# A change to a kernel

A Trainium2 kernel in Tile for eight cores. Each change is traced through the code before it is run; then its result is given, and at the end why.

## The inputs

From the reference program:

~~~python
kernel_name = 'mk_seq_preln_d2_jaxref_r8_7f50ee'
~~~

The reference program's inputs, by name, type and shape, before any split over the cores:

~~~text
L0_attn_x: bfloat16 [2, 512, 256]
L0_attn_Wq: bfloat16 [256, 256]
L0_attn_bq: bfloat16 [256]
L0_attn_Wk: bfloat16 [256, 256]
L0_attn_bk: bfloat16 [256]
L0_attn_Wv: bfloat16 [256, 256]
L0_attn_bv: bfloat16 [256]
L0_attn_Wo: bfloat16 [256, 256]
L0_attn_bo: bfloat16 [256]
L0_ffn_gate_w: bfloat16 [8, 256]
L0_ffn_w_gate: bfloat16 [8, 256, 176]
L0_ffn_w_up: bfloat16 [8, 256, 176]
L0_ffn_w_down: bfloat16 [8, 176, 256]
L0_ffn_sw_gate: bfloat16 [256, 704]
L0_ffn_sw_up: bfloat16 [256, 704]
L0_ffn_sw_down: bfloat16 [704, 256]
L0_ffn_shared_gate_w: bfloat16 [256, 1]
L1_attn_Wqkv: bfloat16 [256, 768]
L1_attn_bqkv: bfloat16 [768]
L1_attn_Wout: bfloat16 [256, 256]
L1_attn_bout: bfloat16 [256]
L1_attn_slopes: bfloat16 [16]
L1_ffn_router_w: bfloat16 [256, 8]
L1_ffn_gate_w: bfloat16 [8, 256, 512]
L1_ffn_up_w: bfloat16 [8, 256, 512]
L1_ffn_down_w: bfloat16 [8, 512, 256]
~~~

## The kernel

This version passes the check below. Parts that the changes do not touch are left out, as marked.

~~~python
import concourse.bass as bass
import concourse.tile as tile
from concourse import mybir
F32 = mybir.dt.float32
F16 = mybir.dt.float16
BF = mybir.dt.bfloat16
I32 = mybir.dt.int32
U32 = mybir.dt.uint32
ACT = mybir.ActivationFunctionType
OP = mybir.AluOpType
X = mybir.AxisListType.X
GROUPS = [list(range(8))]
EPS = 1e-5
LO, HI = 1e-26, 1e37
CAP = 48
def input_shard_spec():
    return {"L0_attn_x": ("core_a", None, None)}
def kernel(tc, ins, outs):
    nc = tc.nc
    with (
        tc.sbuf_pool(name="sb", bufs=1) as sb,
        tc.sbuf_pool(name="wk", bufs=3) as wk,
        tc.psum_pool(name="ps", bufs=2) as ps,
        nc.allow_low_precision("fp16 activations"),
        nc.allow_non_contiguous_dma("small strided loads"),
    ):
        body = Body(tc, nc, sb, wk, ps, ins, outs)
        with tc.manual_schedule():
            body.run()
class Body:
    def __init__(self, tc, nc, sb, wk, ps, ins, outs):
        self.tc, self.nc, self.sb, self.wk, self.ps, self.ins, self.outs = tc, nc, sb, wk, ps, ins, outs
        self.n = 0
        self.tiles = {}
    def t(self, shape, dt, name):
        if name not in self.tiles:
            self.tiles[name] = self.sb.tile(shape, dt, name=name, tag=name)
        return self.tiles[name]
    def w(self, shape, dt, tag, bufs=None):
        self.n += 1
        return self.wk.tile(shape, dt, name=f"{tag}_{self.n}", tag=tag, bufs=bufs)
    def bank(self, shape=(128, 4, 128), dt=F32):
        self.n += 1
        return self.ps.tile(list(shape), dt, name=f"bk_{self.n}", tag="bk", bufs=4)
    def one(self, shape=(128, 512), dt=F32):
        self.n += 1
        return self.ps.tile(list(shape), dt, name=f"one_{self.n}", tag="one", bufs=2)
    def misc(self, shape=(128, 512), dt=F32):
        self.n += 1
        return self.ps.tile(list(shape), dt, name=f"misc_{self.n}", tag="misc", bufs=2)
    def memz(self, eng, t, shape_f32):
        eng.memset(t, 0.0)
    def warm(self, n, cols=512, pool=None):
        if not n:
            return
        p = (pool or self.misc)([128, 512])
        for _ in range(n):
            self.nc.tensor.matmul(p[:, 0:cols], lhsT=self.junk[:, 0:128], rhs=self.junk[:, 0:cols], start=True, stop=True)
    def ln_stat(self, px, act=False, first=False):
        nc = self.nc
        st = self.w([128, 6], F32, "bnst", 2)
        if first:
            nc.scalar.activation(out=self.acc[:], in_=px[:], func=ACT.Copy)
        nc.vector.bn_stats(out=st[:], in_=px[:])
        if not first:
            nc.scalar.activation(out=self.acc[:], in_=px[:], func=ACT.Copy)
        mv = self.w([128, 2], F32, "bnmv", 2)
        nc.vector.bn_aggr(out=mv[:], in_=st[:])
        ve = self.ve = self.w([128, 1], F32, "bnve", 2)
        rs = self.w([128, 1], F32, "bnrs", 2)
        if act:
            nc.vector.tensor_scalar_add(ve[:], mv[:, 1:2], EPS)
            lv = self.w([128, 1], F32, "bnlv", 2)
            nc.scalar.activation(out=lv[:], in_=ve[:], func=ACT.Ln)
            nc.scalar.activation(out=rs[:], in_=lv[:], func=ACT.Exp, scale=-0.5)
        else:
            nc.vector.tensor_scalar_add(ve[:], mv[:, 1:2], EPS)
            nc.gpsimd.tensor_tensor(out=rs[:], in0=ve[:], in1=self.mhalf[:, 0:1], op=OP.pow)
        return mv, rs
    def ln_T(self, name, mv, rs, dve=False):
        nc = self.nc
        xn, hT, lT, pt = [], [], [], []
        for k in range(2):
            xn.append(self.t([128, 128], F32, f"xn{name}{k}"))
            nc.vector.tensor_scalar(
                out=xn[k][:], in0=self.acc[:, k * 128:(k + 1) * 128], scalar1=mv[:, 0:1], scalar2=rs[:], op0=OP.subtract, op1=OP.mult
            )
            pt.append(self.misc([128, 128], F32))
            nc.tensor.transpose(pt[k][:], xn[k][:], self.id32[:])
            hT.append(self.t([128, 128], F16, f"hT{name}{k}"))
        for k in range(2):
            if dve:
                nc.vector.tensor_copy(out=hT[k][:], in_=pt[k][:])
            else:
                nc.scalar.activation(out=hT[k][:], in_=pt[k][:], func=ACT.Copy)
        for k in range(2):
            lT.append(self.t([128, 128], F16, f"lT{name}{k}"))
            nc.vector.tensor_tensor(out=lT[k][:], in0=pt[k][:], in1=hT[k][:], op=OP.subtract)
        return hT, lT, xn
    def router(self, n, hT, lT, wr):
        pr = self.misc([128, n])
        for i, x in enumerate((hT, lT)):
            for k in range(2):
                self.nc.tensor.matmul(pr[:], lhsT=x[k][:], rhs=wr[:, k, :], start=(i + k == 0), stop=(i + k == 2))
        return pr
    def run(self):
        nc, tc, ins, t = self.nc, self.tc, self.ins, self.t
# ... lines 108 to 114 left out
        def load_nat(eng, k):
            wnat[k] = t([128, 2, 256], BF, "nat" + k)
            eng.dma_start(out=wnat[k][:], in_=ins["L0_attn_" + k].rearrange("(o p) c -> p o c", p=128))
        load_nat(nc.sync, "Wk")
        load_nat(nc.scalar, "Wq")
        load_nat(nc.sync, "Wv")
        brow = t([4, 128], BF, "brow")
# ... lines 122 to 143 left out
        nc.gpsimd.memset(self.mhalf[:], -0.5)
        nc.gpsimd.affine_select(out=id32[:], in_=id32[:], pattern=[[1, 128]], compare_op=OP.is_equal, fill=0.0, base=0, channel_multiplier=-1)
        wT = {}
        idb = t([128, 128], BF, "idb")
        idh = self.idh = t([128, 128], F16, "idh")
# ... lines 149 to 169 left out
        def stat(i):
            nc.vector.bn_stats(out=bst[:, i, :], in_=xt[:, i, :])
        def aggr(i):
            nc.vector.bn_aggr(out=bmv[:, i, :], in_=bst[:, i, :])
        def rstd(a):
            nc.vector.tensor_scalar_add(bve[:, a:a + 2], bmv[:, a:a + 2, 1], EPS)
            nc.scalar.activation(out=bve[:, a:a + 2], in_=bve[:, a:a + 2], func=ACT.Ln)
            nc.scalar.activation(out=brs[:, a:a + 2], in_=bve[:, a:a + 2], func=ACT.Exp, scale=-0.5)
        def norm(i):
            nc.vector.tensor_scalar(
                out=xh[:, i, :], in0=xt[:, i, :], scalar1=bmv[:, i, 0:1], scalar2=brs[:, i:i + 1], op0=OP.subtract, op1=OP.mult
            )
# ... lines 182 to 188 left out
        nc.gpsimd.tensor_scalar(out=dif[:], in0=dif[:], scalar1=0.0, scalar2=-1.0, op0=OP.max, op1=OP.mult)
        darg = t([128, 16, 64], F32, "darg")
        dmat = t([128, 16, 64], F16, "dmat")
        def dargs(q):
            nc.gpsimd.tensor_tensor(
                out=darg[:, 8 * q:8 * q + 8], in0=dif[:].unsqueeze(1).to_broadcast([128, 8, 64]),
                in1=slf[:, 8 * q:8 * q + 8].unsqueeze(2).to_broadcast([128, 8, 64]), op=OP.mult,
            )
        def dexp(q):
            nc.scalar.activation(out=dmat[:, 8 * q:8 * q + 8], in_=darg[:, 8 * q:8 * q + 8], func=ACT.Exp)
        dargs(0)
        self.warm(101, 40)
        own_pe = nc.tensor.partition_id() & 3
        def wtrans(k, pt):
            for o in range(2):
                for c in range(2):
                    nc.tensor.transpose(pt[:, c, o, :], wnat[k][:, o, c * 128:(c + 1) * 128], idb[:])
            return pt
        stat(0), stat(1), aggr(0), aggr(1), rstd(0)
        stat(2), stat(3), aggr(2), aggr(3), rstd(2)
        for k in ("Wk", "Wq"):
            pt = wtrans(k, self.one([128, 2, 2, 128], BF))
            wT[k] = t([128, 2, 256], BF, "T" + k)
            nc.scalar.activation(out=wT[k][:], in_=pt[:].rearrange("p c o q -> p c (o q)"), func=ACT.Copy, scale=0.25 if k == "Wq" else 1.0)
        norm(0), norm(1), norm(2), norm(3)
        pxt = [self.misc([128, 2, 256], F16) for _ in range(2)]
        def xtr(i):
            for k in range(2):
                nc.tensor.transpose(pxt[i // 2][:, k, i % 2 * 128:i % 2 * 128 + 128], xh[:, i, k * 128:(k + 1) * 128], idh[:])
        xtr(0), xtr(1)
        nc.scalar.activation(out=xT[:, :, 0:256], in_=pxt[0][:], func=ACT.Copy)
        xtr(2), xtr(3)
        nc.vector.tensor_copy(out=xT[:, :, 256:512], in_=pxt[1][:])
        bpt = self.bank([128, 4], BF)
        nc.tensor.transpose(bpt[:], brow[:], idb[0:4, 0:4])
        ptv = wtrans("Wv", self.bank([128, 2, 2, 128], BF))
        bkc = t([128, 2], F32, "bkc")
        nc.vector.tensor_copy(out=bkc[:], in_=bpt[:, 2:4])
        bqc = t([128, 2], F32, "bqc")
        nc.vector.tensor_scalar_mul(bqc[:], bpt[:, 0:2], 0.25)
        WvT = t([128, 2, 256], BF, "WvT")
        nc.vector.tensor_copy(out=WvT[:], in_=ptv[:].rearrange("p c o q -> p c (o q)"))
        xo = t([128, 256], BF, "xo")
        nc.sync.dma_start(out=xo[:], in_=x[0, bass.ds(own_sp * 128, 128), :])
        load_nat(nc.sync, "Wo")
        grow = t([16, 256], BF, "grow")
        nc.gpsimd.memset(grow[:], 0.0)
        def row(nm, off, n):
            r = t([128, n], BF, "row" + nm + str(off))
            nc.sync.dma_start(out=r[:], in_=ins[nm][off:off + n].partition_broadcast(128))
            return r
# ... lines 240 to 272 left out
        nc.sync.dma_start(out=wout[:], in_=ins["L1_attn_Wout"].rearrange("(k p) c -> p k c", p=128))
        r1b = t([128, 2, 8], BF, "r1b")
        nc.sync.dma_start(out=r1b[:], in_=ins["L1_ffn_router_w"].rearrange("(k p) e -> p k e", p=128))
        boutr = row("L1_attn_bout", 0, 256)
        wg1, wu1, wd1 = [], [], []
        for e in range(8):
            wg1.append(t([128, 2, 512], BF, f"wg1_{e}"))
            wu1.append(t([128, 2, 512], BF, f"wu1_{e}"))
            wd1.append(t([128, 4, 256], BF, f"wd1_{e}"))
        def load1(e):
            nc.sync.dma_start(out=wg1[e][:], in_=ins["L1_ffn_gate_w"][e].rearrange("(k p) i -> p k i", p=128))
            nc.sync.dma_start(out=wu1[e][:], in_=ins["L1_ffn_up_w"][e].rearrange("(k p) i -> p k i", p=128))
            nc.sync.dma_start(out=wd1[e][:], in_=ins["L1_ffn_down_w"][e].rearrange("(c p) h -> p c h", p=128))
        EARLY = 5
        for e in range(EARLY):
            load1(e)
        KT = [t([128, 2, 256], F16, f"KT{i}") for i in range(2)]
        qz = t([128, 2, 8, 128], F16, "qz")
        pqs = {}
        def kproj(g, i):
            pk = self.bank([128, 256])
            for c in range(2):
                nc.tensor.matmul(
                    pk[:], lhsT=wT["Wk"][:, c, g * 128:(g + 1) * 128], rhs=xT[:, c, i * 256:i * 256 + 256], start=(c == 0), stop=(c == 1)
                )
            return pk
        def qproj(g):
            pqs[g] = self.misc([128, 1, 128])
            for c in range(2):
                nc.tensor.matmul(
                    pqs[g][:, 0, :], lhsT=wT["Wq"][:, c, g * 128:(g + 1) * 128], rhs=xT[:, c, bass.ds(own_pe * 128, 128)],
                    start=(c == 0), stop=(c == 1),
                )
        def zq(u, a=0, b=4):
            g, o = u // 2, u % 2 * 4
            nc.vector.scalar_tensor_tensor(
                out=qz[:, g, o + a:o + b, :], in0=pqs[g][:].to_broadcast([128, b - a, 128]), scalar=bqc[:, g:g + 1],
                in1=mask[:, o + a:o + b].unsqueeze(2).to_broadcast([128, b - a, 128]), op0=OP.add, op1=OP.mult,
            )
        def vproj(a):
            pv = self.one([128, 2, 256])
            for i in (a, a + 1):
                for c in range(2):
                    nc.tensor.matmul(pv[:, i - a, :], lhsT=xT[:, c, i * 128:(i + 1) * 128], rhs=WvT[:, c, :], start=(c == 0), stop=(c == 1))
            nc.vector.tensor_copy(out=vaug[:, a:a + 2, :, 0:16], in_=pv[:].rearrange("p t (h d) -> p t h d", h=16))
        pTs = {}
        def ST(u, kc):
            st = self.bank()
            g, o = u // 2, u % 2 * 4
            nc.tensor.matmul(
                st[:].rearrange("p j i -> p (j i)"), lhsT=KT[kc // 2][:, g, kc % 2 * 128:kc % 2 * 128 + 128],
                rhs=qz[:, g, o:o + 4, :].rearrange("p j i -> p (j i)"), start=True, stop=True,
            )
            pTs[u, kc] = self.w([128, 4, 128], BF, "pT", 8)
            nc.scalar.activation(out=pTs[u, kc][:], in_=st[:], func=ACT.Exp)
        def PV(u, kc):
            for j in range(4):
                h = 4 * u + j
                nc.tensor.matmul(
                    po[:, h, :], lhsT=pTs[u, kc][:, j, :], rhs=vaug[:, kc, h, :],
                    start=(u == 0 and kc == 0 and j == 0), stop=(kc == 3), skip_group_check=True,
                )
        rec = t([128, 16], F32, "rec")
        ctxh = t([128, 16, 16], F16, "ctxh")
        am = t([128, 4], F32, "am")
        mn = t([128, 4], F32, "mn")
        def ctx(a, b):
            nc.vector.reciprocal(out=rec[:, a:b], in_=po[:, a:b, 16])
            nc.vector.tensor_tensor(
                out=ctxh[:, a:b, :], in0=po[:, a:b, 0:16], in1=rec[:, a:b].unsqueeze(2).to_broadcast([128, b - a, 16]), op=OP.mult
            )
        def rng(a, b, i):
            nc.vector.tensor_reduce(out=am[:, i:i + 1], in_=po[:, a:b, :], axis=mybir.AxisListType.XY, op=OP.max, apply_absolute_value=True)
            nc.vector.tensor_reduce(out=mn[:, i:i + 1], in_=po[:, a:b, 16], axis=X, op=OP.min)
        qproj(0)
        zq(0)
        pk = kproj(0, 0)
        nc.scalar.activation(out=KT[0][:, 0, :], in_=pk[:], func=ACT.Identity, bias=bkc[:, 0:1])
        pk = kproj(0, 1)
        nc.scalar.activation(out=KT[1][:, 0, :], in_=pk[:], func=ACT.Identity, bias=bkc[:, 0:1])
        qproj(1)
        zq(1)
        ST(0, 0), ST(0, 1), ST(0, 2), ST(0, 3)
        for i in range(2):
            pk = kproj(1, i)
            nc.vector.tensor_scalar(out=KT[i][:, 1, :], in0=pk[:], scalar1=bkc[:, 1:2], scalar2=None, op0=OP.add)
        vproj(0)
        zq(2)
        po = self.misc([128, 16, 17])
        iot = t([128, 8], F32, "iot")
        nc.gpsimd.iota(iot[:], pattern=[[1, 8]], base=0, channel_multiplier=0, allow_small_or_imprecise_dtypes=True)
        pos = t([128, 2], F32, "pos")
        nc.gpsimd.iota(pos[:, 0:1], pattern=[[0, 1]], base=-128, channel_multiplier=1, allow_small_or_imprecise_dtypes=True)
        ineg = t([128, 128], F32, "ineg")
        nc.gpsimd.iota(ineg[:], pattern=[[-1, 128]], base=0, channel_multiplier=0, allow_small_or_imprecise_dtypes=True)
        kdec = t([128, 16], F32, "kdec")
        nc.gpsimd.tensor_tensor(out=kdec[:], in0=slf[:], in1=pos[:, 0:1].to_broadcast([128, 16]), op=OP.mult)
        kdecA = t([64, 16], F32, "kdecA")
        nc.gpsimd.tensor_scalar(out=pos[:, 1:2], in0=pos[:, 0:1], scalar1=64.0, scalar2=None, op0=OP.add)
        nc.gpsimd.tensor_tensor(out=kdecA[:], in0=slf[0:64], in1=pos[0:64, 1:2].to_broadcast([64, 16]), op=OP.mult)
        age = t([128, 4, 3], F32, "age")
        nc.gpsimd.iota(age[:], pattern=[[128, 4], [-128, 3]], base=-128, channel_multiplier=0, allow_small_or_imprecise_dtypes=True)
        val = t([128, 4, 3], F32, "val")
        nc.gpsimd.tensor_scalar(out=val[:], in0=age[:], scalar1=0.0, scalar2=None, op0=OP.is_ge)
        nc.gpsimd.tensor_scalar(out=age[:], in0=age[:], scalar1=0.0, scalar2=-1.0, op0=OP.max, op1=OP.mult)
        slm = t([128, 2, 8], F32, "slm")
        nc.gpsimd.tensor_tensor(out=slm[:], in0=slf[:].rearrange("p (g j) -> p g j", g=2), in1=mask[:].unsqueeze(1).to_broadcast([128, 2, 8]), op=OP.mult)
# ... lines 380 to 397 left out
        dq = dqa
        lt = t([128, 128], F16, "lt")
        nc.gpsimd.memset(lt[:], 1.0)
        nc.gpsimd.affine_select(out=lt[:], in_=lt[:], pattern=[[1, 128]], compare_op=OP.is_ge, fill=0.0, base=-1, channel_multiplier=-1)
        ig = t([128, 8, 64], F16, "ig")
        nc.gpsimd.iota(ig[:], pattern=[[64, 8], [1, 64]], base=0, channel_multiplier=0, allow_small_or_imprecise_dtypes=True)
        nc.gpsimd.affine_select(out=ig[:], in_=ig[:], pattern=[[0, 8], [-1, 64]], compare_op=OP.is_ge, fill=-5.0, base=CAP - 1, channel_multiplier=0)
        base8 = t([1, 8], F16, "base8")
        nc.gpsimd.iota(base8[:], pattern=[[64, 8]], base=0, channel_multiplier=0, allow_small_or_imprecise_dtypes=True)
        col1 = t([128, 1], F16, "col1")
        nc.gpsimd.memset(col1[:], 1.0)
        hS = [t([128, 2, 4, 64], BF, f"hS{g}") for g in range(4)]
        for g in range(4):
            nc.gpsimd.memset(hS[g][:, :, :, CAP:64], 0.0)
        selc = t([128, 8], F16, "selc")
        nc.gpsimd.tensor_tensor(out=selc[:], in0=idh[:, 0:8], in1=idh[:, 32:40], op=OP.add)
        selm = t([128, 8, 64], F16, "selm")
        nc.gpsimd.tensor_copy(out=selm[:], in_=selc[:].unsqueeze(2).to_broadcast([128, 8, 64]))
        cat = t([128, 128], F16, "cat")
        nc.gpsimd.memset(cat[:].bitcast(F32), 0.0)
        ST(1, 0), ST(1, 1)
        vproj(2)
        zq(3)
        PV(0, 0), ST(1, 2), PV(0, 1), ST(1, 3), ST(2, 0), PV(0, 2), PV(0, 3)
        ST(2, 1), PV(1, 0), PV(1, 1), ST(2, 2), PV(1, 2), PV(1, 3), ST(2, 3)
        ctx(0, 8)
        rng(0, 8, 0)
        ptw = self.one([128, 2, 2, 128], BF)
        for o in range(2):
            for c in range(2):
                nc.tensor.transpose(ptw[:, c, o, :], wnat["Wo"][:, o, c * 128:(c + 1) * 128], idb[:])
        WoT = t([128, 2, 256], BF, "WoT")
        nc.vector.tensor_copy(out=WoT[:], in_=ptw[:].rearrange("p c o q -> p c (o q)"))
        pg = self.one([128, 2, 16], BF)
        for k in range(2):
            nc.tensor.transpose(pg[:, k, :], grow[:, k * 128:(k + 1) * 128], idb[0:16, 0:16])
        bvT = t([128, 2], F16, "bvT")
        nc.vector.tensor_copy(out=bvT[:], in_=pg[:, 0:2, 9])
        wr0 = t([128, 2, 16], BF, "wr0")
        nc.vector.tensor_copy(out=wr0[:], in_=pg[:, 0:2, :])
        px = self.one([128, 256])
        cT = t([128, 2, 128], F16, "cT")
        cf = ctxh[:].rearrange("p h d -> p (h d)")
        def octxT(k):
            pc = self.misc([128, 128], F16)
            nc.tensor.transpose(pc[:], cf[:, k * 128:(k + 1) * 128], idh[:])
            nc.vector.tensor_copy(out=cT[:, k, :], in_=pc[:])
        def oproj(k):
            nc.tensor.matmul(px[:], lhsT=cT[:, k, :], rhs=WoT[:, k, :], start=False, stop=(k == 1))
        def obias():
            nc.tensor.matmul(px[:], lhsT=idb[:], rhs=xo[:], start=True, stop=False)
            nc.tensor.matmul(px[:], lhsT=ones[:], rhs=bor[:], start=False, stop=False)
            for k in range(2):
                nc.tensor.matmul(px[:], lhsT=bvT[:, k:k + 1].to_broadcast([128, 128]), rhs=WoT[:, k, :], start=False, stop=False)
        acc = self.acc = t([128, 256], F32, "acc")
        ST(3, 0), PV(2, 0), PV(2, 1)
        octxT(0)
        ST(3, 1), PV(2, 2), PV(2, 3), ST(3, 2), ST(3, 3)
        ctx(8, 12)
        rng(8, 12, 1)
# ... lines 458 to 460 left out
        c32 = t([128, 768], F32, "c32")
        def colsum(i):
            cs = slice(384 * i, 384 * i + 384)
            pc = self.bank([128, 384])
            for k in range(2):
                nc.tensor.matmul(pc[:], lhsT=selw[:], rhs=wqkv[:, k, cs], start=(k == 0), stop=False)
            nc.tensor.matmul(pc[:], lhsT=idh[:], rhs=bqkv[:, cs], start=False, stop=True)
            return lambda: nc.scalar.activation(out=c32[:, cs], in_=pc[:], func=ACT.Copy)
        evac0 = colsum(0)
        rng(12, 16, 2)
        octxT(1)
        self.warm(1, 256)
        oproj(1)
        fin = t([128, 3], F32, "fin")
        nc.vector.tensor_scalar(out=fin[:], in0=am[:, 0:3], scalar1=HI, scalar2=None, op0=OP.is_le)
        fin2 = t([128, 3], F32, "fin2")
        nc.vector.scalar_tensor_tensor(out=fin2[:], in0=mn[:, 0:3], scalar=LO, in1=fin[:], op0=OP.is_ge, op1=OP.mult)
        for q in range(2):
            dexp(q)
        nc.scalar.activation(out=kdec[:], in_=kdec[:], func=ACT.Exp)
        nc.scalar.activation(out=kdecA[:], in_=kdecA[:], func=ACT.Exp)
        nc.scalar.activation(out=coef[:], in_=coef[:], func=ACT.Exp)
        nc.scalar.activation(out=dq[:], in_=dqa[:], func=ACT.Exp)
        evac0()
        mv, rs = self.ln_stat(px, act=True)
        pf = self.misc([1, 1])
        for i in range(3):
            nc.tensor.matmul(pf[:], lhsT=fin2[:, i:i + 1], rhs=one1[:], start=(i == 0), stop=(i == 2))
        colsum(1)()
        self.warm(2)
        flag = t([1, 1], I32, "flag")
        nc.vector.tensor_scalar(out=flag[:], in0=pf[:], scalar1=383.5, scalar2=None, op0=OP.is_lt)
        def attention_max():
            nonlocal po
            po = self.misc([128, 16, 17])
            mx = t([128, 16], F32, "mx")
            for h in range(16):
                g, j = h // 8, h % 8
                st = self.bank([128, 512])
                for i in range(2):
                    nc.tensor.matmul(st[:, i * 256:i * 256 + 256], lhsT=qz[:, g, j, :], rhs=KT[i][:, g, :], start=True, stop=True)
                nc.vector.tensor_reduce(out=mx[:, h:h + 1], in_=st[:], axis=X, op=OP.max, negate=True)
                P = self.w([128, 4, 128], BF, "pT", 8)
                nc.scalar.activation(out=P[:].rearrange("p k i -> p (k i)"), in_=st[:], func=ACT.Exp, bias=mx[:, h:h + 1])
                pp = self.one([128, 4, 128], BF)
                for kc in range(4):
                    nc.tensor.transpose(pp[:, kc, :], P[:, kc, :], idb[:])
                PT = self.w([128, 4, 128], BF, "pT", 8)
                nc.vector.tensor_copy(out=PT[:], in_=pp[:])
                for kc in range(4):
                    nc.tensor.matmul(po[:, h, :], lhsT=PT[:, kc, :], rhs=vaug[:, kc, h, :], start=(kc == 0), stop=(kc == 3))
            ctx(0, 16)
            obias()
            for k in range(2):
                octxT(k), oproj(k)
        with tc.If(nc.values_load(flag[:], min_val=0, max_val=1) != 0):
            attention_max()
            mv2, rs2 = self.ln_stat(px)
            nc.vector.tensor_copy(out=mv[:], in_=mv2[:])
            nc.vector.tensor_copy(out=rs[:], in_=rs2[:])
        nc.scalar.activation(out=scr[:], in_=scr[:], func=ACT.Silu)
        self.warm(1)
        hT, lT, _ = self.ln_T("0", mv, rs, dve=True)
        wm = []
        for nm, wt in (("wgm", wg0), ("wum", wu0)):
            m = t([128, 2, 8, 64], BF, nm)
            nc.gpsimd.memset(m[:, :, :, 48:64], 0.0)
            for k in range(2):
                nc.gpsimd.tensor_copy(out=m[:, k, :, 0:48], in_=wt[:, k, :, 128:176])
            wm.append(m)
        def gu(u, mid=None):
            pu = []
            sl = None
            for q in range(2):
                pu.append(self.bank([128, 3, 128]))
                for c in range(3):
                    for k in range(2):
                        if u < 4:
                            w = (wg0, wu0)[q][:, k, 2 * u + c, 0:128] if c < 2 else wm[q][:, k, 2 * u:2 * u + 2, :].rearrange("p o m -> p (o m)")
                        else:
                            o = (u - 4) * 384 + c * 128
                            w = (sg0, su0)[q][:, k, o:o + 128]
# ... lines 543 to 548 left out
            return pu[1], sl
        def hid(pu, sl, cw=None):
            if cw is not None:
                sc = self.w([128, 3, 128], F32, "sc0")
                nc.vector.tensor_tensor(out=sc[:], in0=cw[:], in1=sl[:], op=OP.mult)
                sl = sc
            h = self.w([128, 3, 128], F16, "h0")
            nc.vector.tensor_tensor(out=h[:], in0=pu[:], in1=sl[:], op=OP.mult)
            return h
        def cweights(u):
            pc = self.misc([128, 3, 128])
            for c in range(3):
                nc.tensor.matmul(pc[:, c, :], lhsT=selc[:, 2 * u + c:2 * u + c + 1].to_broadcast([128, 128]) if c < 2 else selm[:, 2 * u:2 * u + 2, :].rearrange("p o m -> p (o m)"), rhs=catT[:], start=True, stop=True)
            return pc
        pd = self.one([128, 256])
        psd = self.one([128, 256])
        def down(u, h):
            for c in range(3):
                if u < 4:
                    w = wdm[:, 2 * u + c, :] if c < 2 else wdr[:, u, :]
                    nc.tensor.matmul(pd[:], lhsT=h[:, c, :], rhs=w, start=(u + c == 0), stop=(u == 3 and c == 2))
                else:
                    nc.tensor.matmul(psd[:], lhsT=h[:, c, :], rhs=sd0[:, 3 * (u - 4) + c, :], start=(u == 4 and c == 0), stop=(u == 5 and c == 2))
        prs = []
# ... lines 573 to 582 left out
        sgt = t([128, 2], F32, "sgt")
        nc.scalar.activation(out=sgt[:], in_=dsg[:], func=ACT.Tanh, scale=0.5)
        tif = t([128, 8], F32, "tif0")
        nc.vector.tensor_copy(out=tif[:], in_=tix[:])
# ... lines 587 to 590 left out
        nc.vector.tensor_scalar(out=w2[:], in0=sgt[:, 0:1], scalar1=-0.5, scalar2=0.5, op0=OP.mult, op1=OP.add)
        nc.vector.tensor_scalar(out=cat[:, 0:8], in0=iot[:], scalar1=tif[:, 0:1], scalar2=sg[:, 0:1], op0=OP.is_equal, op1=OP.mult)
        nc.vector.tensor_scalar(out=cat[:, 32:40], in0=iot[:], scalar1=tif[:, 1:2], scalar2=w2[:], op0=OP.is_equal, op1=OP.mult)
        g0 = gu(0)
        down(4, h4)
# ... lines 596 to 640 left out
        with tc.collective(replica_groups=GROUPS, shared_outs=[Ua[:]], sems=1) as cc:
# ... lines 642 to 650 left out
            mv, rs = self.ln_stat(pd, first=True)
            self.warm(2, 512, self.bank)
            R4 = t([128, 128], F32, "R4")
            mh = t([128, 1], F16, "mh")
            nc.vector.tensor_copy(out=mh[:], in_=mv[:, 0:1])
            hT, lT, pt = [], [], []
            for k in range(2):
                pt.append(self.misc([128, 128]))
                nc.tensor.transpose(pt[k][:], acc[:, k * 128:(k + 1) * 128], self.id32[:])
            for k in range(2):
                hT.append(t([128, 128], F16, f"rh{k}"))
                nc.scalar.activation(out=hT[k][:], in_=pt[k][:], func=ACT.Copy)
            for k in range(2):
                lT.append(t([128, 128], F16, f"rl{k}"))
                nc.vector.tensor_tensor(out=lT[k][:], in0=pt[k][:], in1=hT[k][:], op=OP.subtract)
                if k == 0:
                    nc.vector.tensor_copy(out=R4[:, 0:2], in_=mh[:].to_broadcast([128, 2]))
# ... lines 668 to 676 left out
            nc.gpsimd.tensor_tensor(out=accb[:], in0=acc[:], in1=boutr[:], op=OP.add)
            pk = self.bank([128, 256])
            pv = self.bank([128, 256])
            pqk = [self.bank([128, 2, 128]) for _ in range(2)]
            def kv(r, k):
                for i, p in enumerate((pk, pv)):
                    nc.tensor.matmul(p[:], lhsT=r[k][:], rhs=wqkv[:, k, 256 + 256 * i:512 + 256 * i], start=(r is hT and k == 0), stop=False)
            kv(hT, 0), kv(hT, 1), kv(lT, 0)
            p4 = self.misc([128, 128])
            nc.tensor.transpose(p4[:], R4[:], self.id32[:])
            R4T = t([128, 128], F16, "R4T")
            nc.scalar.activation(out=R4T[:], in_=p4[:], func=ACT.Copy)
            kv(lT, 1)
            pR = self.misc([128, 128])
            nc.tensor.matmul(pR[:], lhsT=rs[:].to_broadcast([128, 128]), rhs=self.id32[:], start=True, stop=True)
            Rs = t([128, 128], F32, "Rs")
            nc.scalar.activation(out=Rs[:], in_=pR[:], func=ACT.Copy)
            def qkT(i, g):
                for r in (hT, lT):
                    for k in range(2):
                        o = 256 * i + 128 * g
                        nc.tensor.matmul(
                            pqk[i][:, g, :], lhsT=wqkv[:, k, o:o + 128], rhs=r[k][:], start=(r is hT and k == 0), stop=False,
                        )
            def qk4(i, g):
                o = 256 * i + 128 * g
                nc.tensor.matmul(pqk[i][:, g, :], lhsT=W4[:, o:o + 128], rhs=R4T[:], start=False, stop=True)
            qkT(0, 0)
            for i, p in enumerate((pk, pv)):
                nc.tensor.matmul(p[:], lhsT=R4T[:], rhs=W4[:, 256 + 256 * i:512 + 256 * i], start=False, stop=True)
            kd = t([128, 256], F16, "kd")
            hd = "p (h d) -> p h d"
            nc.vector.tensor_tensor(
                out=kd[:].rearrange(hd, h=16), in0=pk[:].rearrange(hd, h=16), in1=kdr[:].unsqueeze(2).to_broadcast([128, 16, 16]), op=OP.mult,
            )
            for dst, sc in ((v1, 1.0), (v2, rs2[:])):
                nc.scalar.activation(out=dst[:, :, 0:4:3, :], in_=pv[:].rearrange("p (a r d) -> p a r d", a=8, r=2), func=ACT.Copy, scale=sc)
            qk4(0, 0), qkT(0, 1), qk4(0, 1)
            qkT(1, 0), qk4(1, 0)
            qn = t([128, 2, 128], F16, "qn")
            nc.vector.tensor_tensor(out=qn[:], in0=pqk[0][:], in1=Rs[:].unsqueeze(1).to_broadcast([128, 2, 128]), op=OP.mult)
            q1 = t([128, 2, 2, 128], F16, "q1")
            k1 = t([128, 2, 128], F16, "k1")
            for r in range(2):
                nc.vector.tensor_scalar_mul(q1[:, :, r, :], qn[:], mask2[:, r:r + 1])
            kdA = t([64, 256], F16, "kdA")
            nc.vector.tensor_tensor(
                out=kdA[:].rearrange(hd, h=16), in0=pk[0:64].rearrange(hd, h=16), in1=kdAr[:].unsqueeze(2).to_broadcast([64, 16, 16]), op=OP.mult,
            )
            def states(p, k, n):
                for g in range(2):
                    for j in range(4):
                        a = 4 * g + j
                        nc.tensor.matmul(p[32 * j:32 * j + 32, g, :], lhsT=k[0:n, 32 * a:32 * a + 32], rhs=v1[0:n, a, 0:4:3, :], start=True, stop=True)
            pU = self.misc([128, 2, 32])
            states(pU, kd, 128)
            U = t([128, 64], F32, "U")
            nc.scalar.activation(out=U[:], in_=pU[:].rearrange("p g e -> p (g e)"), func=ACT.Copy)
            inc = cc.remote_dma_broadcast_einops(Ua[:], U[:], remote_sem=recv, repeat="R p f -> S p R f")
            qkT(1, 1), qk4(1, 1)
            nc.scalar.activation(out=k1[:], in_=pqk[1][:], func=ACT.Copy)
            qd = t([128, 2, 128], F16, "qd")
            nc.gpsimd.tensor_tensor(out=qd[:], in0=qn[:], in1=dq[:], op=OP.mult)
            qB = t([128, 2, 64], F16, "qB")
            nc.gpsimd.tensor_tensor(out=qB[:], in0=qn[:, :, 64:128], in1=dq[:, :, 0:64], op=OP.mult)
            pw = self.one([128, 8])
            for k in range(2):
                nc.tensor.matmul(pw[:], lhsT=col1[:].to_broadcast([128, 128]), rhs=r1b[:, k, :], start=(k == 0), stop=(k == 1))
            nws = t([128, 8], F32, "nws")
            nc.vector.tensor_scalar_mul(nws[:], pw[:], -1.0)
            sd = [t([128, 2, 2, 64], F16, f"sc{j}") for j in range(4)]
            dv = dmat[:].rearrange("p (g j r) i -> p j g r i", g=2, j=4)
            pss = [self.bank([128, 2, 2, 64]) for _ in range(4)]
            for g in range(2):
                for b in range(2):
                    bs = slice(64 * b, 64 * b + 64)
                    for j in range(4):
                        sl = slice(32 * j, 32 * j + 32)
                        nc.tensor.matmul(pss[j][bs, g], lhsT=k1[sl, g, bs], rhs=q1[sl, g, :, bs], start=True, stop=True)
            pA = self.misc([128, 2, 32])
            states(pA, kdA, 64)
            po1 = [self.one([128, 2, 64]), self.misc([128, 2, 64])]
            for p in po1:
                nc.tensor.matmul(p[:].rearrange("p g i -> p (g i)"), lhsT=self.junk[:, 0:128], rhs=self.junk[:, 0:128], start=True, stop=False, skip_group_check=True)
            raw = [self.w([128, 2, 2, 64], F16, "raw", 2) for _ in range(2)]
            for j in range(2, 4):
                nc.scalar.activation(out=raw[j - 2][:], in_=pss[j][:], func=ACT.Copy)
            for j in range(4):
                if j == 2:
                    SA = t([128, 2, 32], F16, "SA")
                    nc.vector.tensor_tensor(
                        out=SA[:], in0=pA[:], in1=bd[:].rearrange("p r e -> p (r e)").unsqueeze(1).to_broadcast([128, 2, 32]), op=OP.mult
                    )
                nc.vector.tensor_tensor(out=sd[j][:], in0=(pss[j] if j < 2 else raw[j - 2])[:], in1=dv[:, j], op=OP.mult)
            def intra(j):
                for g in range(2):
                    for r in range(2):
                        for b in range(2):
                            bs = slice(64 * b, 64 * b + 64)
                            nc.tensor.matmul(
                                po1[b][32 * j:32 * j + 32, g, :], lhsT=v2[bs, 4 * g + j, 2 * r:2 * r + 2, :], rhs=sd[j][bs, g, r, :],
                                start=False, stop=False, skip_group_check=True,
                            )
            def inter(b, S, q):
                for g in range(2):
                    for j in range(4):
                        sl = slice(32 * j, 32 * j + 32)
                        nc.tensor.matmul(po1[b][sl, g, :], lhsT=S[sl, g, :], rhs=q[sl, g, :], start=False, stop=(S is not SA), skip_group_check=True)
            px = self.one([128, 256])
            nc.tensor.matmul(px[:], lhsT=self.id32[:], rhs=accb[:], start=True, stop=False)
            inter(1, SA, qB)
            for j in range(4):
# ... lines 789 to 803 left out
        oT = t([128, 2, 128], F16, "oT")
        nc.scalar.activation(out=oT[:, :, 0:64], in_=po1[0][:], func=ACT.Copy)
        nc.vector.tensor_copy(out=oT[:, :, 64:128], in_=po1[1][:])
        for g in range(2):
            nc.tensor.matmul(px[:], lhsT=oT[:, g, :], rhs=wout[:, g, :], start=False, stop=(g == 1))
        mv, rs = self.ln_stat(px, first=True)
        self.warm(2)
        xr = []
        for k in range(2):
            pt = self.misc([128, 128])
            nc.tensor.transpose(pt[:], acc[:, k * 128:(k + 1) * 128], self.id32[:])
            xr.append(t([128, 128], F32, f"xr{k}"))
            nc.scalar.activation(out=xr[k][:], in_=pt[:], func=ACT.Copy)
        pr = self.bank([128, 8])
        for k in range(2):
            nc.tensor.matmul(pr[:], lhsT=xr[k][:], rhs=wr1[:, k, :], start=(k == 0), stop=(k == 1))
        def gu1(e, halves=1):
            n = 4 // halves
            h = self.w([128, 4, 128], BF, "h1")
            for a in range(halves):
                pu = []
                for q, wt in enumerate((wg1, wu1)):
                    pu.append(self.bank())
                    for c in range(n):
                        o = (a * n + c) * 128
# ... lines 829 to 838 left out
        nc.vector.scalar_tensor_tensor(out=lgr[:], in0=nws[:], scalar=mv[:, 0:1], in1=pr[:], op0=OP.mult, op1=OP.add)
        top = t([128, 8], F32, "top1")
        nc.vector.max(out=top[:], in_=lgr[:])
        oh = t([128, 9], F16, "oh")
        nc.vector.tensor_scalar(out=oh[:, 0:8], in0=lgr[:], scalar1=top[:, 0:1], scalar2=None, op0=OP.is_equal)
        nc.vector.tensor_scalar(out=oh[:, 8:9], in0=top[:, 0:1], scalar1=rs[:], scalar2=17.5, op0=OP.mult, op1=OP.is_gt)
        xh1 = t([128, 2, 128], F16, "xh1")
        nc.vector.tensor_scalar(
            out=xh1[:], in0=acc[:].rearrange("p (k c) -> p k c", k=2), scalar1=mv[:, 0:1], scalar2=rs[:], op0=OP.subtract, op1=OP.mult
        )
        pp = self.misc([128, 8])
        nc.tensor.matmul(pp[:], lhsT=ones[:], rhs=base8[:], start=True, stop=False)
        nc.tensor.matmul(pp[:], lhsT=lt[:], rhs=oh[:, 0:8], start=False, stop=True)
        pn = self.one([1, 9])
        nc.tensor.matmul(pn[:], lhsT=col1[:], rhs=oh[:], start=True, stop=True)
        self.warm(2)
        slot = t([128, 8], F32, "slot")
        slt = t([128, 1], F32, "slt")
        nc.vector.scalar_tensor_tensor(out=slot[:], in0=pp[:], scalar=1.0, in1=oh[:, 0:8], op0=OP.mult, op1=OP.mult, accum_out=slt[:])
        G = t([128, 8, 64], F16, "G")
        nc.vector.tensor_scalar(out=G[:], in0=ig[:], scalar1=slt[:], scalar2=None, op0=OP.is_equal)
        tg = t([128, 1], F32, "tg")
        nc.vector.tensor_scalar(out=tg[:], in0=top[:, 0:1], scalar1=rs[:], scalar2=17.5, op0=OP.mult, op1=OP.min)
        mp = t([128, 1], F32, "mp")
        nc.scalar.activation(out=mp[:], in_=tg[:], func=ACT.Tanh, scale=0.5)
        hP = {}
        for a in range(2):
            for k in (1, 0):
                px = self.bank([128, 4, CAP])
                nc.tensor.matmul(px[:], lhsT=xh1[:, k, :], rhs=G[:, 4 * a:4 * a + 4, 0:CAP], start=True, stop=True)
                hP[a, k] = t([128, 4, CAP], F16, f"hP{a}{k}")
                if k == 0:
                    nc.scalar.activation(out=hP[a, k][:], in_=px[:], func=ACT.Copy)
                else:
                    nc.vector.tensor_copy(out=hP[a, k][:], in_=px[:])
        nc.vector.tensor_scalar(out=mp[:], in0=mp[:], scalar1=0.5, scalar2=0.5, op0=OP.mult, op1=OP.add)
        nmax = t([1, 2], F32, "nmax")
        nc.vector.tensor_reduce(out=nmax[:, 0:1], in_=pn[:, 0:8], axis=X, op=OP.max)
        nc.vector.tensor_reduce(out=nmax[:, 1:2], in_=pn[:], axis=X, op=OP.add)
        nmx = t([1, 1], F32, "nmx")
        nc.vector.tensor_scalar(out=nmx[:], in0=nmax[:, 1:2], scalar1=-128.0, scalar2=float(CAP), op0=OP.add, op1=OP.mult)
        flag1 = t([1, 1], I32, "flag1")
        nc.vector.tensor_scalar(out=flag1[:], in0=nmax[:, 0:1], scalar1=nmx[:], scalar2=CAP + 0.5, op0=OP.add, op1=OP.is_gt)
        GT = t([128, 4, 128], F16, "GT")
        pu2 = {}
        sl2s = {}
        def proj2(g, q):
            pu2[g, q] = self.bank([128, 2, 4, CAP])
            for j in range(2):
                e = 2 * g + j
                for c in range(4):
                    for k in range(2):
                        nc.tensor.matmul(
                            pu2[g, q][:, j, c, :], lhsT=(wg1, wu1)[q][e][:, k, c * 128:c * 128 + 128], rhs=hP[e // 4, k][:, e % 4, :],
                            start=(k == 0), stop=(k == 1),
                        )
        def gate2(g):
            proj2(g, 0)
            sl = self.w([128, 4, 128], F32, "sl1", 3)
            sl2s[g] = sl[:].rearrange("p c i -> p (c i)")[:, 0:8 * CAP].rearrange("p (j c i) -> p j c i", j=2, c=4)
            nc.scalar.activation(out=sl2s[g], in_=pu2[g, 0][:], func=ACT.Silu)
        def up2(g):
            proj2(g, 1)
            nc.vector.tensor_tensor(out=hS[g][:, :, :, 0:CAP], in0=pu2[g, 1][:], in1=sl2s[g], op=OP.mult)
        Y = [t([128, 256], BF, f"Y{g}") for g in range(4)]
        def down2(g):
            py = self.one([128, 256])
            for c in range(4):
                for j in range(2):
                    nc.tensor.matmul(
                        py[64 * j:64 * j + 64, :], lhsT=hS[g][:, j, c, :], rhs=wd1[2 * g + j][:, c, :], start=(c == 0), stop=(c == 3)
                    )
            if g != 2:
                nc.scalar.activation(out=Y[g][:], in_=py[:], func=ACT.Copy)
            else:
                nc.vector.tensor_copy(out=Y[g][:], in_=py[:])
        def down2h(g):
            for b in range(2):
                cs = slice(128 * b, 128 * b + 128)
                py = self.bank([128, 128])
                for c in range(4):
                    for j in range(2):
                        nc.tensor.matmul(
                            py[64 * j:64 * j + 64, :], lhsT=hS[g][:, j, c, :], rhs=wd1[2 * g + j][:, c, cs], start=(c == 0), stop=(c == 3)
                        )
                if b == 0:
                    nc.vector.tensor_copy(out=Y[g][:, cs], in_=py[:])
                else:
                    nc.scalar.activation(out=Y[g][:, cs], in_=py[:], func=ACT.Copy)
        gate2(0)
        pg = self.misc([128, 4, 128], F16)
        for g in range(4):
            nc.tensor.transpose(pg[:, g, :], G[:, 2 * g:2 * g + 2, :].rearrange("p e m -> p (e m)"), idh[:])
        up2(0)
        nc.scalar.activation(out=GT[:], in_=pg[:], func=ACT.Copy)
        gate2(1), up2(1), gate2(2), gate2(3), up2(2), up2(3)
        for g in range(3):
# ... lines 936 to 941 left out
        def down1(e, h):
            pd = self.one([128, 256])
            for c in range(4):
                nc.tensor.matmul(pd[:], lhsT=h[:, c, :], rhs=wd1[e][:, c, :], start=(c == 0), stop=(c == 3))
            nc.vector.scalar_tensor_tensor(
                out=(yb if e == 7 else acc)[:], in0=pd[:], scalar=cm[:, e:e + 1], in1=acc[:], op0=OP.mult, op1=OP.add,
            )
        with tc.If(nc.values_load(flag1[:], min_val=0, max_val=1) != 0):
# ... lines 950 to 958 left out
            cm = t([128, 8], F32, "cm")
            nc.vector.tensor_scalar(out=cm[:], in0=iot[:], scalar1=tif[:], scalar2=mp[:], op0=OP.is_equal, op1=OP.mult)
            for e in range(8):
                down1(e, gu1(e))
        ya = t([128, 8, 256], BF, "ya")
        with tc.collective(replica_groups=GROUPS, shared_outs=[ya[:]], sems=3) as cc:
            part = [slice(0, 43), slice(43, 86), slice(86, 128)]
            inc = [
                cc.remote_dma_broadcast_einops(ya[p], yb[p], remote_sem=cc.sems[i], repeat="R p f -> S p R f")
# ... lines 968 to 973 left out
~~~

## The check

Each version is built for the chip and then run in the instruction-level simulator with its race detector on. The run must end, and the outputs must be finite and agree with the reference within bounds. A version can fail by a data race, a semaphore race, a deadlock, NaN or inf, wrong values, a read of memory that it has not written, or a refusal by the build. The simulator fills memory that was never written with NaN and refuses most reads of bytes that still belong to an earlier tile. Tile gives a tile its slot at its first write; tiles of one tag take their slots in the order in which the code first writes them, while other ready work may be reordered; a deadlock over slots is found when the kernel is built. The race detector takes semaphore waits and drains, with what follows from them, as order. Queue order serves between TensorE's matmuls and transposes, except in the row-tile case below; on another engine it does not order a compute instruction's write after an earlier compute instruction's read, whatever the distance. It also counts as data races, when nothing orders them, two engines on one PSUM bank and 32-partition quadrant, reads included; two matmuls from different row tiles of one tiling mode into one bank and quadrant; and two Pool instructions in which different Q7 cores both read or both write the same 16 partitions, the cores being counted from each operand's start partition. A wait on an engine's compute instruction covers its earlier compute instructions. Most reads of SBUF or PSUM bytes last written under another tensor's name are refused, padding included.

## Change 1, to the kernel above

~~~diff
--- before.py
+++ after.py
@@ -206,11 +206,13 @@
             return pt
         stat(0), stat(1), aggr(0), aggr(1), rstd(0)
         stat(2), stat(3), aggr(2), aggr(3), rstd(2)
-        for k in ("Wk", "Wq"):
-            pt = wtrans(k, self.one([128, 2, 2, 128], BF))
-            wT[k] = t([128, 2, 256], BF, "T" + k)
-            nc.scalar.activation(out=wT[k][:], in_=pt[:].rearrange("p c o q -> p c (o q)"), func=ACT.Copy, scale=0.25 if k == "Wq" else 1.0)
+        ptk = wtrans("Wk", self.one([128, 2, 2, 128], BF))
+        wT["Wk"] = t([128, 2, 256], BF, "TWk")
+        nc.scalar.activation(out=wT["Wk"][:], in_=ptk[:].rearrange("p c o q -> p c (o q)"), func=ACT.Copy)
+        ptq = wtrans("Wq", self.one([128, 2, 2, 128], BF))
         norm(0), norm(1), norm(2), norm(3)
+        wT["Wq"] = t([128, 2, 256], BF, "TWq")
+        nc.vector.tensor_scalar_mul(wT["Wq"][:], ptq[:].rearrange("p c o q -> p c (o q)"), 0.25)
         pxt = [self.misc([128, 2, 256], F16) for _ in range(2)]
         def xtr(i):
             for k in range(2):
@@ -290,7 +292,7 @@
         qz = t([128, 2, 8, 128], F16, "qz")
         pqs = {}
         def kproj(g, i):
-            pk = self.bank([128, 256])
+            pk = (self.one if g else self.bank)([128, 256])
             for c in range(2):
                 nc.tensor.matmul(
                     pk[:], lhsT=wT["Wk"][:, c, g * 128:(g + 1) * 128], rhs=xT[:, c, i * 256:i * 256 + 256], start=(c == 0), stop=(c == 1)
@@ -352,10 +354,11 @@
         nc.scalar.activation(out=KT[1][:, 0, :], in_=pk[:], func=ACT.Identity, bias=bkc[:, 0:1])
         qproj(1)
         zq(1)
-        ST(0, 0), ST(0, 1), ST(0, 2), ST(0, 3)
+        ST(0, 0), ST(0, 1)
         for i in range(2):
             pk = kproj(1, i)
             nc.vector.tensor_scalar(out=KT[i][:, 1, :], in0=pk[:], scalar1=bkc[:, 1:2], scalar2=None, op0=OP.add)
+        ST(0, 2), ST(0, 3), ST(1, 0)
         vproj(0)
         zq(2)
         po = self.misc([128, 16, 17])
@@ -415,7 +418,7 @@
         nc.gpsimd.tensor_copy(out=selm[:], in_=selc[:].unsqueeze(2).to_broadcast([128, 8, 64]))
         cat = t([128, 128], F16, "cat")
         nc.gpsimd.memset(cat[:].bitcast(F32), 0.0)
-        ST(1, 0), ST(1, 1)
+        ST(1, 1)
         vproj(2)
         zq(3)
         PV(0, 0), ST(1, 2), PV(0, 1), ST(1, 3), ST(2, 0), PV(0, 2), PV(0, 3)
@@ -486,7 +489,7 @@
         pf = self.misc([1, 1])
         for i in range(3):
             nc.tensor.matmul(pf[:], lhsT=fin2[:, i:i + 1], rhs=one1[:], start=(i == 0), stop=(i == 2))
-        colsum(1)()
+        evac1 = colsum(1)
         self.warm(2)
         flag = t([1, 1], I32, "flag")
         nc.vector.tensor_scalar(out=flag[:], in0=pf[:], scalar1=383.5, scalar2=None, op0=OP.is_lt)
@@ -518,6 +521,7 @@
             mv2, rs2 = self.ln_stat(px)
             nc.vector.tensor_copy(out=mv[:], in_=mv2[:])
             nc.vector.tensor_copy(out=rs[:], in_=rs2[:])
+        evac1()
         nc.scalar.activation(out=scr[:], in_=scr[:], func=ACT.Silu)
         self.warm(1)
         hT, lT, _ = self.ln_T("0", mv, rs, dve=True)
@@ -734,7 +738,8 @@
             nc.scalar.activation(out=U[:], in_=pU[:].rearrange("p g e -> p (g e)"), func=ACT.Copy)
             inc = cc.remote_dma_broadcast_einops(Ua[:], U[:], remote_sem=recv, repeat="R p f -> S p R f")
             qkT(1, 1), qk4(1, 1)
-            nc.scalar.activation(out=k1[:], in_=pqk[1][:], func=ACT.Copy)
+            for g in range(2):
+                nc.scalar.activation(out=k1[:, g], in_=pqk[1][:, g], func=ACT.Copy)
             qd = t([128, 2, 128], F16, "qd")
             nc.gpsimd.tensor_tensor(out=qd[:], in0=qn[:], in1=dq[:], op=OP.mult)
             qB = t([128, 2, 64], F16, "qB")
@@ -856,7 +861,8 @@
         slt = t([128, 1], F32, "slt")
         nc.vector.scalar_tensor_tensor(out=slot[:], in0=pp[:], scalar=1.0, in1=oh[:, 0:8], op0=OP.mult, op1=OP.mult, accum_out=slt[:])
         G = t([128, 8, 64], F16, "G")
-        nc.vector.tensor_scalar(out=G[:], in0=ig[:], scalar1=slt[:], scalar2=None, op0=OP.is_equal)
+        for a in range(2):
+            nc.vector.tensor_scalar(out=G[:, 4 * a:4 * a + 4], in0=ig[:, 4 * a:4 * a + 4], scalar1=slt[:], scalar2=None, op0=OP.is_equal)
         tg = t([128, 1], F32, "tg")
         nc.vector.tensor_scalar(out=tg[:], in0=top[:, 0:1], scalar1=rs[:], scalar2=17.5, op0=OP.mult, op1=OP.min)
         mp = t([128, 1], F32, "mp")
@@ -867,10 +873,11 @@
                 px = self.bank([128, 4, CAP])
                 nc.tensor.matmul(px[:], lhsT=xh1[:, k, :], rhs=G[:, 4 * a:4 * a + 4, 0:CAP], start=True, stop=True)
                 hP[a, k] = t([128, 4, CAP], F16, f"hP{a}{k}")
-                if k == 0:
-                    nc.scalar.activation(out=hP[a, k][:], in_=px[:], func=ACT.Copy)
-                else:
-                    nc.vector.tensor_copy(out=hP[a, k][:], in_=px[:])
+                for m in (slice(0, 2), slice(2, 4)) if a == 0 else (slice(0, 4),):
+                    if k == 0:
+                        nc.scalar.activation(out=hP[a, k][:, m], in_=px[:, m], func=ACT.Copy)
+                    else:
+                        nc.vector.tensor_copy(out=hP[a, k][:, m], in_=px[:, m])
         nc.vector.tensor_scalar(out=mp[:], in0=mp[:], scalar1=0.5, scalar2=0.5, op0=OP.mult, op1=OP.add)
         nmax = t([1, 2], F32, "nmax")
         nc.vector.tensor_reduce(out=nmax[:, 0:1], in_=pn[:, 0:8], axis=X, op=OP.max)
@@ -908,10 +915,7 @@
                     nc.tensor.matmul(
                         py[64 * j:64 * j + 64, :], lhsT=hS[g][:, j, c, :], rhs=wd1[2 * g + j][:, c, :], start=(c == 0), stop=(c == 3)
                     )
-            if g != 2:
-                nc.scalar.activation(out=Y[g][:], in_=py[:], func=ACT.Copy)
-            else:
-                nc.vector.tensor_copy(out=Y[g][:], in_=py[:])
+            nc.scalar.activation(out=Y[g][:], in_=py[:], func=ACT.Copy)
         def down2h(g):
             for b in range(2):
                 cs = slice(128 * b, 128 * b + 128)
~~~

### Trace

1. The hunks, in order.
 a. The Wk/Wq loop is unrolled: tiles `ptk` and `ptq` (tag "one", 2 slots, 1024 B each). `TWq` is now written by VectorE after the norms.
 b. `kproj` draws from "one" for g=1, still from "bk" for g=0.
 c. `ST(0,2)`, `ST(0,3)` move after the g=1 projections, and `ST(1,0)` moves up to join them.
 d. `ST(1,0)` leaves its old place.
 e. `colsum(1)()` becomes `evac1 = colsum(1)`: one "bk" tile stays unread.
 f. `evac1()` runs after the `tc.If`.
 g. `k1` is copied in two halves out of `pqk[1]`.
 h. `G` is built in two halves of four experts.
 i. `hP[0,k]` is evacuated in two halves.
 j. `down2` always evacuates on ScalarE.

2. Hunk a, operands. `tensor_scalar_mul(wT["Wq"][:], ptq..., 0.25)` has one PSUM input read as bf16 and a bf16 SBUF output. The Trainium skill's PSUM page lets VectorE read any dtype at an element-aligned address, and the 4-byte rule is for writes into PSUM only. Multiplying by 0.25 is a power-of-two scaling, as the old ScalarE copy did. `TWq` has the old name, shape [128,2,256] and a sole writer before `qproj(0)`.

3. Hunk a, slots. Does VectorE wait on something behind it? VectorE order is norms 0..3, then the Wq scale. The norms need `brs` from the `rstd` Ln/Exp on ScalarE, which precede the Wk copy there and need only earlier VectorE statistics. `ptq` needs only `wnat["Wq"]` and `idb`. No edge returns to a later VectorE instruction.

4. Hunk b, tag "one" in first-write order: ptk, ptq, pk(1,0), pk(1,1), pv(0), pv(2), ptw, pg, px.
 pk(1,0) waits for the Wk copy on ScalarE; pk(1,1) waits for the Wq scale on VectorE. Both are issued earlier and both are already needed by the first projections.
 pv(0) waits for the first `KT[0][:, 1, :]` add, pv(2) for the second add or pv(0)'s copy. All are earlier on VectorE than anything that needs pv.
 A [128,256] fp32 tile is 1024 B, inside one 2 KiB bank. No cycle over "one".

5. Hunk b, tag "bk", 4 slots: bpt, ptv, pk(0,0), pk(0,1), ST(0,0), ST(0,1), then ST(0,2), ST(0,3), ST(1,0). ST(0,0) needs bpt's VectorE copies done; ST(0,2) needs pk(0,0)'s ScalarE read. Each reader is issued before the tile that reuses the slot.

6. Hunk c, data. `ST(1,0)` has u=1, so g=0, o=4: it reads `qz[:, 0, 4:8]`, written by `zq(1)`, which stands above it, and `KT[0][:, 0, 0:128]`, written by the first ScalarE Identity. `ST(0,2)` reads `KT[1][:, 0, 0:128]`, from the second. The g=1 adds write `KT[i][:, 1, :]`, a disjoint half. Nothing is read before it is written.

7. Hunks c and d, the "pT" ring of 8. Allocation order is still (0,0)..(0,3), (1,0), (1,1), (1,2), (1,3), (2,0). The ninth, ST(2,0), needs `PV(0,0)` finished; `PV(0,0)` precedes it on TensorE. Its operands `pTs[0,0]` and `vaug` come from ScalarE Exp and `vproj(0)`. The relative order of ST calls has not changed, so later dictionary keys exist too.

8. "misc" around the same place: pqs[0] ends with zq(1), pqs[1] is last read by zq(3), and `po` takes the slot of pqs[0]. `octxT(0)` comes after zq(3). This tag is untouched by the change.

9. Hunk e, the suspicion: does the held `pc` starve `attention_max`? Inside the If, 16 calls of `self.bank([128, 512])` run while one of 4 "bk" slots waits for a reader after the If. If slots went strictly round, the fourth or earlier `st` would wait on `evac1` for ever. The printed code settles how slots go: `px = self.one(...)` is live through the If, as `obias()` and `oproj` write it at the end of `attention_max`, while 16 `pp = self.one(...)` run between with 2 slots. Round-robin could not build that, so a free slot is taken. Here three "bk" slots remain: h=0,1,2 take them, h=3 reuses h=0's after its max and Exp, h=15 likewise. All readers are inside the block. Closed.

10. Hunk f, contents. `colsum` returns a lambda over its own call's `cs` = 384:768 and `pc`, so no late binding error occurs. `c32[:, 384:768]` is written after the If; no line left out lies between the old place and the new one, and the printed lines between do not read `c32`. The reader is in lines left out, all later. `pc` is freed by `evac1` on ScalarE before `gu` draws banks; ScalarE reaches it without any `gu` result. Is `pc` overwritten if the branch is taken? Its slot is still owned, so no `st` lands there.

11. Hunk g, a bank question: `pqk[1]` is [128,2,128] fp32, 1024 B, both halves in one bank. The copy of `[:, 0]` needs only `qk4(1,0)` by data, while `qkT(1,1)` writes the other half; the skill's PSUM page says such a ScalarE read beside a TensorE write collides even at disjoint columns. The copy is traced after `qk4(1,1)`, and Tile serializes same-bank accesses of two engines within a tensor. The printed `ctx(0, 8)` on `po`, followed by `PV(2,0)` into other columns of the same bank, relies on that same ordering. So both copies follow `qk4(1,1)`. `k1` gets all of its 256 columns, and `pss` reads `k1[sl, g, bs]` for g=0 and 1.

12. Hunk h: a=0 writes `G[:, 0:4]`, a=1 writes `G[:, 4:8]`, from equal slices of `ig`, each [128,4,64]. `slt` is the accumulator output of the preceding VectorE instruction; a same-engine read of it needs a semaphore, and Tile emits those from the tracked write. The a=0 matmul reads `G[:, 0:4, 0:48]`; the transposes for `GT` read experts 0..7 in pairs, all covered.

13. Hunk i: the conditional yields slices 0:2 and 2:4 for a=0, and 0:4 for a=1. Each `px` tile has one evacuating engine: ScalarE for k=0, VectorE for k=1. `px[:, m]` is [128,2,48] to an equal fp16 shape. Experts 0..3 are all written before `proj2(0,0)` reads `hP[0,k][:, e % 4]`. `px` is 768 B and is released after its second half.

14. Hunk j: the g=2 `py` is read by ScalarE into bf16 `Y[2]`, the same bytes and name. The wait follows the `py` tile on either engine. `down2h` is unchanged. Its callers are partly left out in lines 936 to 941; no needed name is removed.

15. Weighing. The riskiest new access is the "bk" tile held over the If; three free slots and the `px`/`pp` pattern close it. Next is the half copy of `pqk[1]`, closed by bank-level ordering. No operand is illegal, no byte lacks a writer, and values are the same up to exact scaling. The forecast is that the version passes.

Verdict before the run: it passes the check (chance of passing: 88 in 100).

### Result

The version deadlocked.

~~~text
concourse.bass_interp.DeadlockException: Deadlock detected!
Tile bk_65_754 (needed by I-751, BassTileConditionalBlock from kernel.py::519) is waiting for a slot of tag 'bk' of pool 'ps' (bufs=4); only 1 of that tag's slots is held (by bk_62_728), but this control-flow block can't start until as many are free as its body uses.
If the tiles on a line above must be live at the same time, raise bufs= for their tag or give some of them another tag.
Core 0, ins I-1051, InstActivation from kernel.py::471 deadlocked waiting for instruction I-751, BassTileConditionalBlock from kernel.py::519 to start in instruction I-1051
Core 0, ins I-1052, InstActivation from kernel.py::525 deadlocked waiting for instruction I-1051, InstActivation from kernel.py::471 to start in instruction I-1052
Core 0, ins I-1054, InstMatmult from kernel.py::58 deadlocked waiting for instruction I-1037, InstMatmult from kernel.py::446 to start in instruction I-1054
Core 0, ins I-1054, InstMatmult from kernel.py::58 deadlocked waiting for instruction I-751, BassTileConditionalBlock from kernel.py::519 to start in instruction I-1054
Core 0, ins I-1056, InstTensorScalarPtr from kernel.py::85 deadlocked waiting for instruction I-1049, InstTensorCopy from kernel.py::522 to complete in instruction I-1056
Core 0, ins I-1056, InstTensorScalarPtr from kernel.py::85 deadlocked waiting for instruction I-1042, InstActivation from kernel.py::66 to complete in instruction I-1056
Core 0, ins I-1056, InstTensorScalarPtr from kernel.py::85 deadlocked waiting for instruction I-1050, InstTensorCopy from kernel.py::523 to complete in instruction I-1056
Core 0, ins I-1056, InstTensorScalarPtr from kernel.py::85 deadlocked waiting for instruction I-751, BassTileConditionalBlock from kernel.py::519 to start in instruction I-1056
Core 0, ins I-1058, InstMatmult from kernel.py::89 deadlocked waiting for instruction I-1056, InstTensorScalarPtr from kernel.py::85 to complete in instruction I-1058
[cut]
~~~

## Trying a fix

The message says that the conditional I-751 (line 519) needs slots of "bk" for bk_65, but bk_62 holds one of four. Counting names from `pf` (61), bk_62 is the `pc` of `colsum(1)`, and bk_65 is the first `st` in `attention_max`. Here the block starts only when all the "bk" slots its body uses are free. Sixteen `st` tiles use the whole ring, so three free slots do not suffice. I-1051 (line 471), the Copy that releases `pc`, is called by `evac1()` after the If and waits for I-751 to start: a cycle. The change's late `evac1()` set it off. A repair must leave no "bk" tile open across the If. Calling the whole `colsum(1)()` afterwards does so and keeps the ScalarE copy behind the branch; copying before the If would lose that.

~~~diff
--- before.py
+++ after.py
@@ -490,5 +490,4 @@
         for i in range(3):
             nc.tensor.matmul(pf[:], lhsT=fin2[:, i:i + 1], rhs=one1[:], start=(i == 0), stop=(i == 2))
-        evac1 = colsum(1)
         self.warm(2)
         flag = t([1, 1], I32, "flag")
@@ -522,5 +521,5 @@
             nc.vector.tensor_copy(out=mv[:], in_=mv2[:])
             nc.vector.tensor_copy(out=rs[:], in_=rs2[:])
-        evac1()
+        colsum(1)()
         nc.scalar.activation(out=scr[:], in_=scr[:], func=ACT.Silu)
         self.warm(1)
~~~

No "bk" tile is then open at the If: `evac0()` has read the first column sum, and the Exps have read the `ST` banks. The second `pc` takes a slot after the block and frees it by its own Copy before `gu` draws banks. Its operands are persistent, and `c32[:, 384:768]` is still written at the traced place. PSUM space is unchanged. The remaining risk is a fault elsewhere in change 1 that the build's deadlock hid. Chance of passing: 90 in 100.

The patched version passed the check.

The run confirms that drawing the second column sum behind the branch ends the deadlock; no chip ran it. The patch cures the fault for the check. Its matmuls can no longer run before the If. "A repair must leave no "bk" tile open" is too strong: a body using fewer slots might do, untested. "Its operands are persistent" guesses at left-out lines for `selw`, `wqkv` and `bqkv`.

## Why change 1 failed

The deciding rule comes from the message: where the body uses none of the tiles that hold a tag's slots, a control-flow block starts only when as many slots of that tag are free as its body uses. The branch is one scheduling unit, and under `tc.manual_schedule()` it keeps its place in the written order, so a tile that the body does not use, and whose only reader stands behind the block, keeps its slot until after the block. Before the change, `colsum(1)()` copied its `pc` out ahead of the branch, so the tile held no slot when the block had to start.

On a chip. The build stops while the instructions are being ordered, so no program exists and nothing reaches a chip.

The trace in hindsight. Step 9 went wrong. It asked the right question and closed it with "a free slot is taken. Here three "bk" slots remain", assuming it enough that slots are handed out one by one inside the branch. The precedent does not carry over. `px` is used by the body itself (`obias()`, `oproj`), whereas `pc` is foreign to the body and read only after it. How the builder counts "one" with `px` live is not settled by the message.

Visible beforehand were `bufs=4`, 16 `self.bank` calls in the branch, and a reader moved from before the block to after it. With the block treated as one unit, those make a cycle as soon as the body claims all four.

Step 10 repeated the error with "`pc` is freed by `evac1` on ScalarE", asking only whether ScalarE needs a `gu` result to get there, not whether the block ahead of it could start. Step 15 rested on it. The remaining hunks stand in the patched version, which passed as a whole; that run found no fault in them but tested none alone.

To carry over. When a change moves a tile's last read from before a `tc.If` to after it, check whether the body draws on the same tag. Count the slots that the whole body may claim at its start, not those that one trip through it needs.
